# A change to a kernel

A Trainium2 kernel in raw Bass. Each change is traced through the code before it is run; then its result is given, and at the end why.

## The inputs

From the reference program:

~~~python
kernel_name = 'mk_conv_preact_d2_conv_nchw128_1a9ae1'
~~~

The reference program's inputs, by name, type and shape:

~~~text
x: float32 [16, 128, 64, 64]
L0_conv_g_pos: float32 [3, 128, 128, 3, 3]
L0_conv_g_neg: float32 [3, 128, 128, 3, 3]
L0_conv_bias: float32 [128]
L0_conv_input_factor: float32 []
L0_conv_output_factor: float32 []
L1_conv_Wq: float32 [64, 128]
L1_conv_Wk: float32 [64, 128]
L1_conv_Wv: float32 [64, 128]
L1_conv_B: float32 [64, 64]
L1_conv_Wm: float32 [128, 64]
~~~

## The kernel

This version passes the check below. Parts that the changes do not touch are left out, as marked.

~~~python
from contextlib import ExitStack
import concourse.bass as bass
from concourse import mybir
ALU = mybir.AluOpType
ACT = mybir.ActivationFunctionType
F32 = mybir.dt.float32
F16 = mybir.dt.float16
I16 = mybir.dt.int16
P = 128
B, H, W = 16, 64, 64
NP = 3
IC = 64
GROUP = 4
EPS = 1e-5
ROWS = 16
NG = H // ROWS
PX = ROWS * W
HALF = PX // 2
TILES = ROWS // 4
HPX = 2 * PX
HALVES = 2
STEPS = HALVES * NP
SLOTS = 6 * STEPS
RING = 4
# ... lines 25 to 40 stand in the diff
X_MOMENTS = 15
COMBINE = (20, 0)
DOUBLE = (17, 35)
RESIDUAL = (23, 8)
BIAS = (17, 32)
X1_STATS = (26, 31, 8, 9)
X1_SPREAD = 12
X1_GROUP = 15
LOW = (28, 33, 8, 11)
X1_MOMENTS = 15
LEVEL = (17, 19, 20, 24)
QUANTISE = (18, 20, 21, 25)
SQUARE = (19, 21, 24, 26)
CUBIC = (20, 22, 27, 33)
TRANSFORM = (26, 29, 3, 11)
HIGH = (30, 32, 6, 14)
LAST_ORDER = (("keys_values", 0), ("keys_values", 1), ("sums", 0), ("keys_values", 2), ("sums", 1),
              ("keys_values", 3), ("queries", 0), ("sums", 2), ("queries", 1), ("sums", 3), ("queries", 2),
              ("mix", 0), ("queries", 3), ("mix", 1), ("mix", 2), ("mix", 3))
LEVELS = 127.0
C = 0.6 / LEVELS
ALPHA = 0.1 * C * C
WSCALE = 64.0
STEP = 2.0 ** -8
CSCALE = 4.0
PRODUCTS = 6
KAPPA = C * 0.01 / STEP / CSCALE
CLIP = 16.0 / STEP
ROOT = (KAPPA * ALPHA) ** 0.5
def conv_layers_kernel(nc, x, g_pos, g_neg, bias, in_factor, out_factor, Wq, Wk, Wv, Bm, Wm, out):
    x_v = x.rearrange("b c h w -> c b (h w)")
    out_v = out.rearrange("b c h w -> c b (h w)")
    gp_v = g_pos.rearrange("i o c y x -> o i (c y x)")
    gn_v = g_neg.rearrange("i o c y x -> o i (c y x)")
    ctx = ExitStack()
    with ctx:
        def sb(name, shape, dt=F32):
            return ctx.enter_context(nc.sbuf_tensor(name, shape, dt))
        def sem(name):
            return ctx.enter_context(nc.semaphore(name))
        xr = [sb(f"xr{i}", [P, H * W]) for i in range(RING)]
        f = sb("f", [P, H + 2, W])
        T = sb("T", [P, 2, 3, H // 4, 2, W], F16)
        shared = sb("shared", [P, NP * 4 * 3 * P + 4 * 3 * P])
        y2 = [shared[:, k * PX:(k + 1) * PX] for k in range(2)]
        pieces = [shared[:, 4 * PX + k * HALF:4 * PX + (k + 1) * HALF] for k in range(4)]
        t32 = sb("t32", [P, 3, TILES, 2, W])
        WH = sb("WH", [P, NP, 3, PRODUCTS, P], F16)
        WL = sb("WL", [P, NP, 3, PRODUCTS, P], F16)
        q16 = [sb(f"q16{i}", [P, PX], I16) for i in range(2)]
# ... lines 91 to 158 left out
        last_pair = ctx.enter_context(nc.psum_tensor("L", [P, 2, HALF], F32))
        L = [last_pair[:, i, :] for i in range(2)]
# ... lines 161 to 171 left out
        consts_made = sem("consts_made")
# ... lines 173 to 219 left out
        totalled = [sem("totalled0"), sem("totalled1")]
        averaged = [sem("averaged0"), sem("averaged1")]
        spread = [sem("spread0"), sem("spread1")]
        grouped = [sem("grouped0"), sem("grouped1")]
        gstats = [sem("gstats0"), sem("gstats1")]
        gmean = [sem("gmean0"), sem("gmean1")]
        gvar = [sem("gvar0"), sem("gvar1")]
        pool_step = [sem("pool_step0"), sem("pool_step1")]
        scale_made = sem("scale_made")
        scale_ready = sem("scale_ready")
        z_scale = sem("z_scale")
        zf_ready = sem("zf_ready")
        z_made = sem("z_made")
        zl_ready = sem("zl_ready")
        zh_ready = sem("zh_ready")
        last_zf = sem("last_zf")
        last_zl = sem("last_zl")
        kv_ready = sem("kv_ready")
        exp_ready = sem("exp_ready")
        ekv_ready = sem("ekv_ready")
        nd_ready = sem("nd_ready")
        den_log = sem("den_log")
        guess_ready = sem("guess_ready")
        rec_ready = sem("rec_ready")
        refined = sem("refined")
        last_ratio = sem("last_ratio")
        q_ready = sem("q_ready")
        q_copied = sem("q_copied")
        weighted = sem("weighted")
        o_ready = sem("o_ready")
        mix_ready = sem("mix_ready")
        evicted = sem("evicted")
        y_added = [sem("y_added0"), sem("y_added1")]
        second_done = sem("second_done")
        def waits_apart(eng, *waits):
            values = [v if isinstance(v, int) else eng.to_reg(v) for _, v in waits]
            eng.wait_ge(consts_made, 1)
            for (s, _), v in zip(waits, values):
                eng.wait_ge(s, v)
        def turn_pair(n):
            return (A[0], A[1], last_pair)[min(n, 2)]
        def turned(n):
            return turn_pair(n)[:, :, :].rearrange("p a n -> p (a n)")[:, 0:PRODUCTS * P]
        def tap_weights(i):
            return gp[:, i * CK:(i + 1) * CK].rearrange("p (c y x) -> p x y c", y=3, x=3)
        PLACE = ((0, 0), (2, 0), (2, 1), (1, 0), (1, 1), (0, 1))
        block = ctx.enter_context(nc.Block())
        def f_rows(q):
            return f[:, 1 + q * ROWS:1 + (q + 1) * ROWS, :].rearrange("p r w -> p (r w)")
        def integers(q):
# ... lines 270 to 276 stand in the diff
            prev2, prev = images[:2]
            last = B - 1 if isinstance(p, int) and p >= B - 1 else None
            if prev2:
                table = TAIL if last and p - 2 == B - 2 else STEADY
                for k, at in enumerate(table[name]):
                    if at == slot + SLOTS:
                        return p - 2, 2, k
            if prev and (images[2] or not last):
                table = TAIL if last and p - 1 == B - 2 else STEADY
                for k, at in enumerate(table[name]):
                    if at == slot:
                        return p - 1, 3, k
            return None
        def phases(eng, phase):
            phase(0, 0, (False, False, True, True))
            phase(1, 1, (False, True, True, True))
            for p in range(2, 2 + RING):
                phase(p, p % RING, (True, True, True, True))
            with eng.Fori(2 + RING, B - 5, RING) as p:
                for k in range(RING):
                    phase(p + k, (2 + k) % RING, (True, True, True, True))
            phase(B - 2, (B - 2) % RING, (True, True, True, True))
            phase(B - 1, (B - 1) % RING, (True, True, True, False))
            phase(B, B % RING, (True, True, False, False))
        @block.sync
        def _(sp):
            def load(image, m, g):
                cols = slice(g * PX, (g + 1) * PX)
                sp.dma_start(xr[m][:, cols].rearrange("p (a n) -> p a n", a=1),
                             x_v[:, bass.ds(image, 1), cols]).then_inc(loaded[g], 16)
            def store(image, m, k):
                if isinstance(image, int) and image == B - 1:
                    sp.wait_ge(second_done, k + 1)
                else:
                    sp.wait_ge(y_added[k % 2], nth(image, 32, 16 * (k // 2) + 15))
                cols = slice(k * PX, (k + 1) * PX)
                sp.dma_start(out_v[:, bass.ds(image, 1), cols],
                             xr[m][:, cols].rearrange("p (a n) -> p a n", a=1)
                             ).then_inc(stored[k], 16)
            for g in range(NG):
                load(0, 0, g)
            for t, src in ((gp, gp_v), (gn, gn_v)):
                sp.dma_start(t[:, 0:CK], src[:, 0, :]).then_inc(g_loaded[0], 16)
            sp.dma_start(inf[:, :], in_factor.partition_broadcast(P)).then_inc(factors_loaded, 16)
            sp.dma_start(bcol[:, :], bias.rearrange("(c a) -> c a", a=1)).then_inc(factors_loaded, 16)
            sp.dma_start(outf[:, :], out_factor.partition_broadcast(P)).then_inc(factors_loaded, 16)
            for i in range(1, NP):
                sp.dma_start(gp[:, i * CK:(i + 1) * CK], gp_v[:, i, :]).then_inc(g_loaded[i], 16)
                sp.dma_start(gn[:, i * CK:(i + 1) * CK], gn_v[:, i, :]).then_inc(g_loaded[i], 16)
            sp.dma_start(wqk_in[0:IC, :], Wq).then_inc(small_loaded, 16)
# ... lines 327 to 337 left out
            def phase(p, m, images):
# ... lines 339 to 342 left out
                if isinstance(p, int) and p == 0:
                    sp.wait_ge(w_turned, 9)
                    sp.wait_ge(sums_made, NP)
                if isinstance(p, int) and p == 1:
                    sp.wait_ge(w_diff, NP)
                    sp.wait_ge(small_turned, 1)
                if nxt and not (isinstance(p, int) and p + 2 >= B):
# ... lines 350 to 356 left out
                if not cur:
                    for k in range(NG):
                        store(p - 1, (m + 3) % RING, k)
            phases(sp, phase)
            for k in range(NG):
                sp.wait_ge(stored[k], 16 * B)
        @block.tensor
        def _(pe):
            def turn_weights(i, y):
                if y == 0:
                    pe.wait_ge(sums_made, i + 1)
                d = tap_weights(i)
                n = i * 3 + y
                if n >= 3:
                    pe.wait_ge(w_done, n)
                bank = turned(n)
                for j in range(PRODUCTS):
                    src = d[:, 0 if j == 0 else 2, y, :] if j in (0, 5) else U[:, i, j - 1, y, :]
                    last = nc.tensor.matmul(bank[:, j * P:(j + 1) * P], src,
                                            (eye4 if j == 5 else ident)[:, :], start=True, stop=True)
                last.then_inc(w_turned, 1)
            def turn_small():
                pe.wait_ge(small_loaded, 16 * 7)
                pe.wait_ge(w_done, 9)
                nc.tensor.transpose(L[0][:, 0:P], wqk_in, ident[:, :])
                nc.tensor.transpose(L[0][:, P:P + IC], wv_in[0:IC, :], ident[0:IC, 0:IC])
                nc.tensor.transpose(L[1][:, 0:P], bm_in, ident[:, :])
                nc.tensor.transpose(L[1][:, P:2 * P], wm_in, ident[:, :]).then_inc(small_turned, 1)
            def taps(bank, plane, parity, h, j, fresh):
                pair, e = PLACE[j]
                tiles = slice(2 * h * TILES, 2 * (h + 1) * TILES)
                out = bank.rearrange("p (t w) -> p t w", w=W)
                for y, lo, hi in ((1, 0, W), (0, 1, W), (2, 0, W - 1)):
                    wh, wl = WH[:, plane, y, j, :], WL[:, plane, y, j, :]
                    th, tl = (T[:, part, pair, tiles, e, y - 1 + lo:y - 1 + hi] for part in range(2))
                    to = out[:, :, lo:hi]
                    nc.tensor.matmul(to, wh, th, start=fresh and y == 1, stop=False, skip_group_check=True)
                    nc.tensor.matmul(to, wh, tl, start=False, stop=False, skip_group_check=True)
                    done = nc.tensor.matmul(to, wl, th, start=False, stop=y == 2, skip_group_check=True)
                return done
            def others_read(p, slots, images):
                prev2, prev, cur, nxt = images
                for slot in slots:
                    if slot == X_GROUP and nxt:
                        pe.wait_ge(gvar[0], nth(p + 1, 1, 0))
                    if slot == X1_GROUP and prev:
                        pe.wait_ge(gvar[1], nth(p - 1, 1, 0))
                second_read(p, slots, images)
            def second_read(p, slots, images):
                for slot in slots:
# ... lines 407 to 413 stand in the diff
                prev2, prev, cur, nxt = images
                h, i = divmod(n, NP)
                if j == 2:
                    if i == 0:
                        pe.wait_ge(th_ready, nth(p, NP * NG, NP * (2 * h + 2) - 1))
                        pe.wait_ge(tl_ready, nth(p, NG, 2 * h + 1))
                    if not prev and h == 0:
                        pe.wait_ge(w_done, 3 * (i + 1))
                    if prev or n:
                        pe.wait_ge(m2_copied, nth(p, STEPS, n - 1))
                    if n:
                        others_read(p, range(6 * n - 6, 6 * n), images)
                    elif prev:
                        earlier = (not (isinstance(p, int) and p <= 2), prev2, True, True)
                        others_read(p - 1, range(SLOTS - 6, SLOTS), earlier)
                if j == 1 and (prev or n >= 2):
                    pe.wait_ge(rounded, nth(p, STEPS, n - 2))
                bank = (low_pair if j in (2, 4) else A[n % 2])[:, j // 3, :]
                done = taps(bank, i, parity, h, j, True)
                if j == 4:
                    done.then_inc(low_ready, 1)
                if j == 3:
                    done.then_inc(mid_ready, 1)
            def outer(p, parity, n, j):
                h, i = divmod(n, NP)
                if j == 0:
                    pe.wait_ge(mid_mixed, nth(p, STEPS, n))
                done = taps(A[n % 2][:, j // 5, :], i, parity, h, j, False)
                if j == 5:
                    done.then_inc(conv_ready, 1)
            def group_stats(which, image):
                pe.wait_ge(spread[which], nth(image, 1, 0))
                nc.tensor.matmul(low_pair[:, which, 0:GROUP + 1], gsum[:, :], gin[which][:, :],
                                 start=True, stop=True).then_inc(grouped[which], 1)
            def project(bank, cols, w, parts=range(3), crossed=False):
                high, low = (t[:, cols * IC:(cols + 1) * IC] for t in wqkv)
                for m in parts:
                    lhsT, rhs = ((high, zh[w]), (low, zh[w]), (high, zl[w]))[m]
                    for h in range(2):
                        src = rhs[:, h * HALF:(h + 1) * HALF]
                        out = bank[h * IC:(h + 1) * IC, :]
                        if crossed:
                            src = rhs.rearrange("p (r c n) -> p c r n", r=2, n=QUART)[:, h]
                            out = by_half(out)
                        last = nc.tensor.matmul(out, lhsT, src, start=m == 0, stop=m == 2, skip_group_check=True)
                return last
            def keys_values(image, k, w):
                pe.wait_ge(zh_ready, nth(image, NG, k))
                if isinstance(image, int) and image == 0 and k == 0:
# ... lines 463 to 468 stand in the diff
                    pe.wait_ge(last_zl, k // 2 + 1)
                elif isinstance(image, int) and image == B - 1:
                    pe.wait_ge(zl_ready, nth(image, 2 * NG, k))
                else:
                    pe.wait_ge(zl_ready, nth(image, 2 * NG, 2 * k + 1))
                project(banks[w][0], 1, w, (2,))
                project(banks[w][1], 2, w, (2,)).then_inc(kv_ready, 1)
            def numerator_denominator(image, k, w):
                waits_apart(pe, (ekv_ready, nth(image, NG, k)))
                for out, src in zip(sums[w], (ek[w], ekv[w])):
                    for c in range(2):
                        for r in range(2):
                            rows = slice(r * IC, (r + 1) * IC)
                            last = nc.tensor.matmul(out[c * IC:(c + 1) * IC, r, :], eb2[rows, rows],
                                                    src[rows, c * QUART:(c + 1) * QUART], start=True, stop=True)
                last.then_inc(nd_ready, 1)
            def queries():
                project(low_pair[:, 0, :], 0, 0, crossed=True).then_inc(q_ready, 1)
            def last_queries(k):
                pe.wait_ge(last_ratio, k + 1)
                project(banks[k][0], 0, k, crossed=True).then_inc(q_ready, 1)
            def mix(w, out):
                for part in range(2):
                    at = slice(part * QUART, (part + 1) * QUART)
                    for r in range(2):
                        rows = slice(r * IC, (r + 1) * IC)
                        for c in range(2):
                            cols = slice(c * IC, (c + 1) * IC)
                            last = nc.tensor.matmul(out[r][cols, at], wmf[rows, cols], rec[w][rows, at],
                                                    start=True, stop=True)
                last.then_inc(mix_ready, 1)
# ... lines 500 to 506 stand in the diff
                        others_read(p, range(6 * n, slot), images)
                    elif slot == 0:
                        pe.wait_ge(m2_copied, nth(p - 1, STEPS, STEPS - 1))
                        others_read(p - 1, range(SLOTS - 6, SLOTS), (True, True, True, False))
                    else:
                        others_read(p, range(slot), images)
                    if X_GROUP == slot and images[3]:
# ... lines 514 to 527 stand in the diff
                for slot in range(SLOTS):
                    n, place = divmod(slot, 6)
                    if cur and place < 4:
                        middle(p, m % 2, n, (2, 4, 1, 3)[place], images)
                    if place >= 4 and n == 0 and prev and cur:
                        outer(p - 1, 1 - m % 2, STEPS - 1, (0, 5)[place - 4])
                    if slot == 1 and not cur:
                        outer(p - 1, 1 - m % 2, STEPS - 1, 0)
                        outer(p - 1, 1 - m % 2, STEPS - 1, 5)
                    if place >= 4 and n > 0 and cur:
                        outer(p, m % 2, n - 1, (0, 5)[place - 4])
                    if not prev and slot in (2, 3, 4, 8, 9, 10):
                        turn_weights(1 + slot // 6, place - 2)
                    if not prev and slot == 13:
                        turn_small()
                    if slot == X_GROUP and nxt:
                        pe.wait_ge(m2_copied, nth(p, STEPS, n))
                        second_read(p, range(6 * n, slot), images)
                        group_stats(0, p + 1)
                    if slot == X1_GROUP and prev:
                        if cur:
                            pe.wait_ge(m2_copied, nth(p, STEPS, n))
                            second_read(p, range(6 * n, slot), images)
                        else:
                            second_read(p, range(slot), images)
                        group_stats(1, p - 1)
                    second_layer(p, slot, images)
                if not cur:
                    for stage, k in LAST_ORDER:
                        if stage == "keys_values":
                            keys_values(p - 1, k, k)
                        elif stage == "sums":
                            numerator_denominator(p - 1, k, k)
                        elif stage == "queries":
                            last_queries(k)
                        else:
                            pe.wait_ge(o_ready, nth(p - 1, NG, k))
                            mix(k, banks[k])
            pe.wait_ge(consts_made, 1)
            group_stats(0, 0)
            for y in range(3):
                turn_weights(0, y)
            phases(pe, phase)
        @block.scalar
        def _(act):
            def high_weights(i):
                for y in range(3):
                    n = 3 * i + y
                    act.wait_ge(w_turned, n + 1)
                    nc.scalar.copy(WH[:, i, y, :, :].rearrange("p j o -> p (j o)"), turned(n)).then_inc(w_high, 1)
# ... lines 578 to 585 left out
            def level(image, m, q):
# ... lines 587 to 589 left out
                if not (isinstance(image, int) and image == 0 and q < 2):
# ... lines 591 to 593 left out
            def cubic(image, q):
                b = q % 2
                act.wait_ge(quantised, nth(image, NG, q))
                if not (isinstance(image, int) and image == 0):
# ... lines 598 to 600 left out
            def rows_high(image, parity, g):
                act.wait_ge(t_ready, nth(image, NG, g))
                if not (isinstance(image, int) and image == 0):
# ... lines 604 to 626 left out
            def channel_stats(which, src, image, q, before):
                if q == 0:
                    if not (isinstance(image, int) and image == 0):
# ... lines 630 to 659 left out
                nc.scalar.copy(m2[:, :, :], low_pair[:, :, :]).then_inc(m2_copied, 1)
            def adc_round(p, n, first):
                h, i = divmod(n, NP)
                act.wait_ge(conv_ready, nth(p, STEPS, n))
                if not first or h:
                    act.wait_ge(first_done if i else summed, nth(p, HALVES, h - 1))
                nc.scalar.copy(u[i].rearrange("p (t k c) -> p k t c", k=4, c=W)[:, 0:4:3],
                               A[n % 2][:, :, :].rearrange("p e (t w) -> p e t w", w=W)).then_inc(rounded, 1)
            def double(p, h):
                act.wait_ge(rounded, nth(p, STEPS, NP * h))
                act.wait_ge(inner_made, nth(p, STEPS, NP * h))
                nc.scalar.activation(u[0], u[0], ACT.Identity, scale=2.0).then_inc(doubled, 1)
            def add_bias(p, m, h):
                xh = xr[m][:, h * HPX:(h + 1) * HPX]
                nc.scalar.activation(xh, xh, ACT.Identity, bias=bcol[:, :]).then_inc(biased, 1)
            def z_high(image, m, k, w):
                if k == 0:
                    act.wait_ge(z_scale, nth(image, 1, 0))
                nc.scalar.activation(zh[w], xr[m][:, k * PX:(k + 1) * PX], ACT.Identity,
                                     bias=bi2[:, :], scale=rs[1][:, :]).then_inc(zh_ready, 1)
            def z_split(image, m, k):
                if k == 0:
                    act.wait_ge(z_scale, nth(image, 1, 0))
                if k or not (isinstance(image, int) and image == 0):
                    act.wait_ge(zl_ready, nth(image, 2 * NG, 2 * k - 1))
                nc.scalar.activation(z32[:, :], xr[m][:, k * PX:(k + 1) * PX], ACT.Identity,
                                     bias=bi2[:, :], scale=rs[1][:, :]).then_inc(z_made, 1)
                act.wait_ge(z_made, nth(image, NG, k))
                if k or not (isinstance(image, int) and image == 0):
                    act.wait_ge(q_ready, nth(image, NG, k - 1))
                nc.scalar.copy(zh[0], z32[:, :]).then_inc(zh_ready, 1)
            def exponent(image, k, w):
                act.wait_ge(kv_ready, nth(image, NG, k))
                nc.scalar.activation(ek[w], banks[w][0], ACT.Exp, scale=1.0 / WSCALE).then_inc(exp_ready, 1)
            def guess(image, k, w):
                act.wait_ge(nd_ready, nth(image, NG, k))
                nc.scalar.activation(by_half(ek[w]), sums[w][0], ACT.Ln).then_inc(den_log, 1)
                act.wait_ge(den_log, nth(image, NG, k))
                nc.scalar.activation(rec[w], ek[w], ACT.Exp, scale=-1.0).then_inc(guess_ready, 1)
            def copy_queries(image, k):
                act.wait_ge(q_ready, nth(image, NG, k))
                nc.scalar.copy(q32, low_pair[:, 0, :]).then_inc(q_copied, 1)
            def evict(image, k):
                act.wait_ge(mix_ready, nth(image, NG, k))
                if k >= 2 or not (isinstance(image, int) and image == 0):
                    act.wait_ge(y_added[k % 2], nth(image, 32, 16 * (k // 2) - 1))
                nc.scalar.activation(y2[k % 2].rearrange("p (r c n) -> p c r n", r=2, n=QUART),
                                     low_pair[:, :, :].rearrange("p c (r n) -> p c r n", r=2), ACT.Identity,
                                     scale=1.0 / WSCALE).then_inc(evicted, 1)
            def second_layer(p, m, slot, images):
# ... lines 710 to 722 stand in the diff
            def phase(p, m, images):
                prev2, prev, cur, nxt = images
                first = not prev
                before, two_before, after = (m + 3) % RING, (m + 2) % RING, (m + 1) % RING
                for slot in range(SLOTS):
                    n, place = divmod(slot, 6)
                    if first and slot == 0:
                        level(0, 0, 3)
                    if first and slot == 1:
                        cubic(0, 3)
                    if place == 0 and n < 2 and prev and cur:
                        adc_round(p - 1, STEPS - 2 + n, False)
                    if not cur and slot in (0, 2):
                        adc_round(p - 1, STEPS - 2 + slot // 2, False)
                    if place == 0 and n >= 2 and cur:
                        adc_round(p, n - 2, first)
                    if place == 2 and cur:
                        copy_m2(p, n, first)
                    second_layer(p, m, slot, images)
                    if first and slot in (3, 9):
                        high_weights(1 + slot // 9)
                    if first and slot == 14:
                        small_weights()
                    if nxt and slot in X_STATS:
                        q = X_STATS.index(slot)
                        stats_x(p + 1, after, q, (0, p + 1, q - 1) if q else (1, p - 1, 1) if prev else (0, p, 3))
                    if not cur and slot == X1_STATS[2]:
                        last_stats(before)
                    if prev and cur and slot in X1_STATS[2:]:
                        q = X1_STATS.index(slot)
                        stats_x1(p - 1, before, q,
                                 (1, p - 1, 2) if q == 3 else (0, p + 1, 3) if nxt else (1, p - 1, 1))
                    if cur and slot in X1_STATS[:2]:
                        q = X1_STATS.index(slot)
                        stats_x1(p, m, q, (1, p, 0) if q else (1, p - 1, 3) if prev else (0, p + 1, 3))
                    if cur and slot in DOUBLE:
                        double(p, DOUBLE.index(slot))
                    if cur and slot in BIAS:
                        add_bias(p, m, BIAS.index(slot))
                    if cur and slot in HIGH[2:]:
                        rows_high(p, m % 2, HIGH.index(slot))
                    if nxt and slot in LEVEL:
                        level(p + 1, after, LEVEL.index(slot))
                    if nxt and slot in SQUARE:
                        cubic(p + 1, SQUARE.index(slot))
                    if nxt and slot in HIGH[:2]:
                        rows_high(p + 1, 1 - m % 2, HIGH.index(slot))
                if not cur and prev:
                    z_high(p - 1, before, 0, 0)
                    z_high(p - 1, before, 1, 1)
# ... lines 773 to 780 left out
            act.wait_ge(consts_made, 1)
# ... lines 782 to 797 left out
        def _(dve):
# ... lines 799 to 876 left out
            def group_moments(which, image):
# ... lines 878 to 880 left out
                waits_apart(dve, (gstats[which], nth(image, 1, 0)))
# ... lines 882 to 893 left out
            def mixed(p, slot):
# ... lines 895 to 897 left out
                return () if isinstance(p, int) and p == 0 else (p - 1, STEPS - 1)
            def transform(image, g, mixed):
                dve.wait_ge(f_ready, nth(image, NG, min(g + 1, NG - 1)))
                if not (isinstance(image, int) and image == 0 and g == 0):
                    dve.wait_ge(th_ready, nth(image, NP * NG, NP * g - 1))
                    dve.wait_ge(tl_ready, nth(image, NG, g - 1))
                if mixed:
                    dve.wait_ge(mid_mixed, nth(mixed[0], STEPS, mixed[1]))
# ... lines 906 to 933 left out
            def mix_middle(p, n, images):
# ... lines 935 to 945 left out
                elif prev:
# ... lines 947 to 983 left out
                nc.vector.tensor_scalar(u[2], u[2], CLIP, -CLIP, ALU.min, ALU.max).then_inc(clipped_last, 1)
                dve.wait_ge(summed, nth(p, HALVES, h))
                dve.wait_ge(clipped_last, nth(p, HALVES, h))
                nc.vector.tensor_tensor(u[1], u[1], u[2], ALU.add).then_inc(combined, 1)
                dve.wait_ge(combined, nth(p, HALVES, h))
                dve.wait_ge(biased, nth(p, HALVES, h))
                nc.vector.scalar_tensor_tensor(out=xh, in0=u[1], scalar=fin[:, :], in1=xh, op0=ALU.mult, op1=ALU.add
                                               ).then_inc(first_done, 1)
            def last_residual(m):
                p, h = B - 1, 1
                dve.wait_ge(rounded, nth(p, STEPS, NP * h + 2))
                dve.wait_ge(inner_made, nth(p, STEPS, NP * h + 2))
                dve.wait_ge(summed, nth(p, HALVES, h))
                dve.wait_ge(biased, nth(p, HALVES, h))
                for c in range(2):
                    cols = slice(c * PX, (c + 1) * PX)
                    xh = xr[m][:, (2 + c) * PX:(3 + c) * PX]
                    nc.vector.tensor_scalar(u[2][:, cols], u[2][:, cols], CLIP, -CLIP, ALU.min, ALU.max
                                            ).then_inc(clipped_last if c else tail_part, 1)
                    if c:
                        dve.wait_ge(clipped_last, nth(p, HALVES, h))
                    else:
                        dve.wait_ge(tail_part, 1)
                    nc.vector.tensor_tensor(u[1][:, cols], u[1][:, cols], u[2][:, cols], ALU.add
                                            ).then_inc(combined if c else tail_part, 1)
                    if c:
                        dve.wait_ge(combined, nth(p, HALVES, h))
                    else:
                        dve.wait_ge(tail_part, 2)
                    nc.vector.scalar_tensor_tensor(out=xh, in0=u[1][:, cols], scalar=fin[:, :], in1=xh,
                                                   op0=ALU.mult, op1=ALU.add).then_inc(first_done if c else tail_part, 1)
            def last_sums(m):
                count = 1.0 * PX
                dve.wait_ge(first_done, HALVES * B)
                for h in range(2):
                    at = 3 * PX + h * HALF
                    nc.vector.bn_stats(hst[:, h, :], xr[m][:, at:at + HALF]).then_inc(tail_stats, 1)
                dve.wait_ge(tail_stats, 2)
                nc.vector.bn_aggr(hmv[:, :], hst[:, 0:2, :].rearrange("p a b -> p (a b)")).then_inc(tail_stats, 1)
                dve.wait_ge(tail_stats, 3)
                nc.vector.tensor_scalar(hch[:, :], hmv[:, 0:1], shift[1][:, :], None, ALU.add).then_inc(tail_stats, 1)
                dve.wait_ge(tail_stats, 4)
                nc.vector.tensor_scalar(moments[1][:, 0, 3:4], hch[:, :], count, None, ALU.mult).then_inc(tail_moments, 1)
                nc.vector.scalar_tensor_tensor(out=hmv[:, 0:1], in0=hch[:, :], scalar=hch[:, :], in1=hmv[:, 1:2],
                                               op0=ALU.mult, op1=ALU.add).then_inc(tail_stats, 1)
                dve.wait_ge(tail_stats, 5)
                nc.vector.tensor_scalar(moments[1][:, 1, 3:4], hmv[:, 0:1], count, None, ALU.mult).then_inc(tail_moments, 1)
                dve.wait_ge(tail_moments, 2)
            def weighted_values(image, k, w):
                dve.wait_ge(exp_ready, nth(image, NG, k))
# ... lines 1034 to 1039 stand in the diff
                nc.vector.tensor_tensor(sums[w][0], sums[w][0], by_half(rec[w]), ALU.mult).then_inc(rec_ready, 1)
                dve.wait_ge(rec_ready, nth(image, NG, k))
                nc.vector.scalar_tensor_tensor(out=by_half(rec[w]), in0=sums[w][0], scalar=2.0, in1=by_half(rec[w]),
                                               op0=ALU.subtract, op1=ALU.mult).then_inc(refined, 1)
                dve.wait_ge(refined, nth(image, NG, k))
                dve.wait_ge(weighted, nth(image, NG, k))
                nc.vector.scalar_tensor_tensor(out=by_half(rec[w]), in0=sums[w][1], scalar=-1.0 / WSCALE,
                                               in1=by_half(rec[w]), op0=ALU.mult, op1=ALU.mult).then_inc(o_ready, 1)
            def last_ratio_of(k):
                image = B - 1
                dve.wait_ge(guess_ready, nth(image, NG, k))
                nc.vector.tensor_tensor(sums[k][0], sums[k][0], by_half(rec[k]), ALU.mult).then_inc(rec_ready, 1)
                dve.wait_ge(rec_ready, nth(image, NG, k))
                nc.vector.scalar_tensor_tensor(out=by_half(rec[k]), in0=sums[k][0], scalar=2.0, in1=by_half(rec[k]),
                                               op0=ALU.subtract, op1=ALU.mult).then_inc(refined, 1)
                dve.wait_ge(refined, nth(image, NG, k))
                nc.vector.tensor_tensor(by_half(rec[k]), sums[k][1], by_half(rec[k]), ALU.mult).then_inc(last_ratio, 1)
            def last_gate(k):
                dve.wait_ge(q_ready, nth(B - 1, NG, k))
                dve.wait_ge(last_ratio, k + 1)
                nc.vector.scalar_tensor_tensor(out=rec[k], in0=banks[k][0], scalar=-1.0 / WSCALE, in1=rec[k],
                                               op0=ALU.mult, op1=ALU.mult).then_inc(o_ready, 1)
            def second_residual(image, m, k, w):
                dve.wait_ge(mix_ready, nth(image, NG, k))
                for h in range(2):
                    xh = xr[m][:, k * PX:(k + 1) * PX].rearrange("p (r c n) -> p c r n", r=2, n=QUART)[:, h]
                    last = nc.vector.scalar_tensor_tensor(out=xh, in0=by_half(banks[w][h]), scalar=1.0 / WSCALE,
                                                          in1=xh, op0=ALU.mult, op1=ALU.add)
                last.then_inc(second_done, 1)
            def last_z_low(image, m, k):
                z32 = (t32[:, :, :, :, :].rearrange("p j t e w -> p (j t e w)")[:, 0:PX],
                       duo_flat[:, 0:PX])[k // 2]
                dve.wait_ge(z_scale, nth(image, 1, 0))
                nc.vector.tensor_scalar(z32, xr[m][:, k * PX:(k + 1) * PX], rs[1][:, :], bi2[:, :],
                                        ALU.mult, ALU.add).then_inc(last_zf, 1)
                dve.wait_ge(last_zf, k // 2 + 1)
                dve.wait_ge(zh_ready, nth(image, NG, k))
                nc.vector.tensor_tensor(zl[k], z32, zh[k], ALU.subtract).then_inc(last_zl, 1)
            def second_layer(p, m, slot, images):
                at = second("KV_DVE", p, slot, images)
                if at:
                    weighted_values(at[0], at[2], 0)
                at = second("SUMS_DVE", p, slot, images)
                if at:
                    ratio(at[0], at[2], 0)
            def phase(p, m, images):
                prev2, prev, cur, nxt = images
                first = not prev
                before, two_before = (m + 3) % RING, (m + 2) % RING
                for slot in range(SLOTS):
# ... lines 1090 to 1105 left out
                    if cur and slot in TRANSFORM[2:]:
                        g = TRANSFORM.index(slot)
                        transform(p, g, mixed(p, slot))
# ... lines 1109 to 1129 left out
                    if nxt and slot in TRANSFORM[:2]:
                        transform(p + 1, TRANSFORM.index(slot), mixed(p, slot))
# ... lines 1132 to 1170 left out
        def _(pool):
# ... lines 1172 to 1187 left out
            nc.gpsimd.memset(mhalf[:, :], -0.5).then_inc(consts_made, 1)
            pool.wait_ge(consts_made, 1)
# ... lines 1190 to 1194 left out
            def inverse_std(which, image):
                s = pool_step[which]
                waits_apart(pool, (gvar[which], nth(image, 1, 0)))
# ... lines 1198 to 1200 left out
            def scale_x(image):
                inverse_std(0, image)
                pool.wait_ge(pool_step[0], nth(image, 2, 1))
                if not (isinstance(image, int) and image == 0):
# ... lines 1205 to 1208 left out
                waits_apart(pool, (scale_made, nth(image, 1, 0)))
                nc.gpsimd.tensor_scalar(bi1[:, :], gmv[0][:, 0:1], sc1[:, :], -1.0, ALU.mult, ALU.mult
                                        ).then_inc(scale_ready, 1)
            def scale_z(image):
                inverse_std(1, image)
                waits_apart(pool, (pool_step[1], nth(image, 2, 1)))
                nc.gpsimd.tensor_scalar(bi2[:, :], gmv[1][:, 0:1], rs[1][:, :], -1.0, ALU.mult, ALU.mult
                                        ).then_inc(z_scale, 1)
            def z_rest(image, k):
                for h in range(2):
                    cols = slice(h * HALF, (h + 1) * HALF)
                    waits_apart(pool, (zh_ready, nth(image, NG, k)))
                    nc.gpsimd.tensor_tensor(zl[0][:, cols], z32[:, cols], zh[0][:, cols], ALU.subtract
                                            ).then_inc(zl_ready, 1)
            def z_low(image, m, k, w):
                for h in range(2):
                    c = 2 * k + h
                    done = 2 * (k // 2) + h
                    if done == 0:
                        waits_apart(pool, (z_scale, nth(image, 1, 0)))
                    else:
                        waits_apart(pool, (zl_ready, nth(image, 2 * NG, done - 1)))
# ... lines 1231 to 1237 left out
            def rows_low(image, parity, g):
                for pair in range(3):
                    waits_apart(pool, (th_ready, nth(image, NP * NG, NP * g + pair)))
# ... lines 1241 to 1245 left out
            def add_mix(image, m, k):
                waits_apart(pool, (evicted, nth(image, NG, k)))
                nc.gpsimd.dma_start(xr[m][:, k * PX:(k + 1) * PX], y2[k % 2], accum_op=ALU.add
                                    ).then_inc(y_added[k % 2], 16)
            def second_layer(p, m, slot, images):
                at = second("Z_POOL", p, slot, images)
                if at:
                    z_rest(at[0], at[2])
                at = second("ADD_POOL", p, slot, images)
                if at:
                    add_mix(at[0], (m + at[1]) % RING, at[2])
            def phase(p, m, images):
                prev2, prev, cur, nxt = images
                before, two_before = (m + 3) % RING, (m + 2) % RING
                for slot in range(SLOTS):
# ... lines 1261 to 1298 left out
~~~

## The check

Each version is built for the chip and then run in the instruction-level simulator with its race detector on. The run must end, and the outputs must be finite and agree with the reference within bounds. A version can fail by a data race, a semaphore race, a deadlock, NaN or inf, wrong values, a read of memory that it has not written, or a refusal by the build. The simulator fills memory that was never written with NaN and refuses most reads of bytes that still belong to an earlier tile.

## Change 1, to the kernel above

~~~diff
--- before.py
+++ after.py
@@ -25,16 +25,16 @@
 KV_PE = (21, 32, 39, 45)
 SUMS_PE = (22, 33, 40, 46)
 KV_ACT = (21, 32, 39, 44)
-MIX_ACT = (32, 40, 44, 57)
 SUMS_ACT = (23, 34, 41, 45)
+MIX_ACT = SUMS_ACT[1:] + (59,)
 Z_ACT = (18, 25, 35, 41)
 KV_DVE = (22, 33, 40, 46)
 SUMS_DVE = (24, 35, 42, 49)
 Z_POOL = (18, 25, 35, 42)
-ADD_POOL = (35, 42, 49, 59)
-TAIL = {"KV_PE": (20, 26, 32, 36), "SUMS_PE": (22, 28, 34, 38), "MIX_PE": (26, 32, 36, 39),
-        "KV_ACT": (20, 26, 32, 36), "SUMS_ACT": (22, 28, 34, 43), "MIX_ACT": (26, 32, 36, 46), "Z_ACT": (18, 23, 29, 35),
-        "KV_DVE": (21, 27, 33, 36), "SUMS_DVE": (23, 29, 35, 44), "Z_POOL": (18, 23, 29, 35), "ADD_POOL": (27, 33, 37, 48)}
+ADD_POOL = (35, 42, 49, 60)
+TAIL = {"KV_PE": (20, 26, 32, 36), "SUMS_PE": (22, 28, 34, 38), "MIX_PE": (28, 34, 38, 39),
+        "KV_ACT": (20, 26, 32, 36), "SUMS_ACT": (22, 28, 34, 43), "MIX_ACT": (28, 34, 43, 46), "Z_ACT": (18, 23, 29, 35),
+        "KV_DVE": (21, 27, 33, 36), "SUMS_DVE": (23, 29, 35, 44), "Z_POOL": (18, 23, 29, 35), "ADD_POOL": (29, 35, 44, 48)}
 X_STATS = (0, 2, 4, 6)
 X_SPREAD = 9
 X_GROUP = 14
@@ -270,7 +270,7 @@
             return q16[q % 2][:, :].bitcast(F16)
         def nth(image, per_image, m, back=0):
             return image * per_image + (m + 1 - back * per_image)
-        STEADY = {"KV_PE": KV_PE, "SUMS_PE": SUMS_PE, "MIX_PE": KV_PE[1:] + (KV_PE[0] + SLOTS,),
+        STEADY = {"KV_PE": KV_PE, "SUMS_PE": SUMS_PE, "MIX_PE": SUMS_PE[1:] + (SUMS_PE[0] + SLOTS,),
                   "KV_ACT": KV_ACT, "SUMS_ACT": SUMS_ACT, "MIX_ACT": MIX_ACT, "Z_ACT": Z_ACT,
                   "KV_DVE": KV_DVE, "SUMS_DVE": SUMS_DVE, "Z_POOL": Z_POOL, "ADD_POOL": ADD_POOL}
         def second(name, p, slot, images):
@@ -407,7 +407,7 @@
                     at = second("MIX_PE", p, slot, images)
                     if at:
                         pe.wait_ge(evicted, nth(at[0], NG, at[2]))
-                    at = second("SUMS_PE", p, slot, images)
+                    at = second("KV_PE", p, slot, images)
                     if at:
                         pe.wait_ge(q_copied, nth(at[0], NG, at[2]))
             def middle(p, parity, n, j, images):
@@ -463,6 +463,8 @@
                     pe.wait_ge(small_done, 1)
                 if w:
                     pe.wait_ge(rounded, STEPS * B)
+                elif k or not (isinstance(image, int) and image == 0):
+                    pe.wait_ge(o_ready, nth(image, NG, k - 1))
                 project(banks[w][0], 1, w, (0, 1))
                 project(banks[w][1], 2, w, (0, 1))
                 if isinstance(image, int) and image == B - 1 and k % 2 == 0:
@@ -500,7 +502,9 @@
             def second_layer(p, slot, images):
                 n, place = divmod(slot, 6)
                 values, mixed, summed_up = (second(name, p, slot, images) for name in ("KV_PE", "MIX_PE", "SUMS_PE"))
-                if mixed or summed_up:
+                if values or mixed:
+                    if mixed:
+                        pe.wait_ge(consts_made, 1)
                     assert not images[2] or 2 <= place < 5
                     if images[2]:
                         pe.wait_ge(m2_copied, nth(p, STEPS, n))
@@ -514,14 +518,13 @@
                         pe.wait_ge(gvar[0], nth(p + 1, 1, 0))
                     if X1_GROUP == slot and images[1]:
                         pe.wait_ge(gvar[1], nth(p - 1, 1, 0))
-                if mixed:
-                    pe.wait_ge(o_ready, nth(mixed[0], NG, mixed[2]))
                 if values:
                     keys_values(values[0], values[2], 0)
+                    queries()
                 if mixed:
+                    waits_apart(pe, (o_ready, nth(mixed[0], NG, mixed[2])))
                     mix(0, (low_pair[:, 0, :], low_pair[:, 1, :]))
                 if summed_up:
-                    queries()
                     numerator_denominator(summed_up[0], summed_up[2], 0)
             def phase(p, m, images):
                 prev2, prev, cur, nxt = images
@@ -710,13 +713,13 @@
                 at = second("KV_ACT", p, slot, images)
                 if at:
                     exponent(at[0], at[2], 0)
+                    copy_queries(at[0], at[2])
                 at = second("MIX_ACT", p, slot, images)
                 if at:
                     evict(at[0], at[2])
                 at = second("SUMS_ACT", p, slot, images)
                 if at:
                     guess(at[0], at[2], 0)
-                    copy_queries(at[0], at[2])
                 at = second("Z_ACT", p, slot, images)
                 if at:
                     z_split(at[0], (m + at[1]) % RING, at[2])
@@ -1034,6 +1037,7 @@
                 nc.vector.scalar_tensor_tensor(out=ekv[w], in0=banks[w][1], scalar=1.0 / WSCALE, in1=ek[w],
                                                op0=ALU.mult, op1=ALU.mult).then_inc(ekv_ready, 1)
             def ratio(image, k, w):
+                dve.wait_ge(den_log, nth(image, NG, k))
                 dve.wait_ge(q_copied, nth(image, NG, k))
                 nc.vector.tensor_tensor(sums[w][1], sums[w][1], by_half(q32), ALU.mult).then_inc(weighted, 1)
                 dve.wait_ge(guess_ready, nth(image, NG, k))
~~~

### Trace

1. Hunks in order.
 - Tables: `MIX_ACT` becomes (34, 41, 45, 59); `ADD_POOL` ends at 60; TAIL moves MIX_PE, MIX_ACT and ADD_POOL later.
 - `STEADY["MIX_PE"]` becomes (33, 40, 46, 58).
 - `second_read` waits `q_copied` for KV_PE slots.
 - `keys_values` gains an `o_ready` wait for w = 0.
 - PE `second_layer`: `queries()` follows `keys_values`; mix moves beside sums; extra `consts_made` waits.
 - ACT: `copy_queries` moves behind `exponent`.
 - DVE: `ratio` gains a `den_log` wait.

2. Slot legality. `assert not images[2] or 2 <= place < 5` now covers KV and MIX. STEPS = 6, SLOTS = 36. KV steady 21, 32, 39→3, 45→9 have places 3, 2, 3, 3; MIX 33, 40→4, 46→10, 58→22 have places 3, 4, 4, 4. TAIL in phase B-1: KV 20, 26, 32 have place 2; MIX 28, 34 have place 4. The assert holds.

3. `low_pair` ownership. Does mix overwrite queries before ACT has copied them? At slot 21 queries(0) writes `low_pair[:, 0, :]`; at slot 22 mix(3) of the image before runs `others_read(p, range(18, 22))`. Slot 21 is in KV_PE, so `pe.wait_ge(q_copied, ...)` is issued. Pairs 32/33, 3/4 and 9/10 fall into the same group of six slots likewise. The next `middle` with j == 2 reads slots 6n-6..6n and waits both `q_copied` and `evicted`. Before queries, `m2_copied(p, n)` is waited. Slots 14 and 15 for group_stats contain no KV or MIX entry, and their own `second_read` covers earlier slots. No PSUM conflict here.

4. Removed `o_ready` wait ahead of `keys_values`. Who still protects `banks[0]`, which probably shares PSUM with `sums[0]` (definitions left out)? The new `elif` waits `o_ready` at nth(image, 4, k-1). For image 1, k = 0 this is 4, all of image 0; for k = 2 it is 6. `o_ready(k-1)` follows `weighted` and `refined` on DVE, thus `guess_ready`, `den_log` and `nd_ready` too. Image 0, k = 0 is excused and has `small_done`. The last image with w = 0 has only k = 0 and waits for 60, image 14 complete. w > 0 keeps `rounded`.

5. `q32` and `ek`. copy_queries(k) now runs earlier: can it overwrite `q32` while ratio(k-1) reads it? ACT waits `q_ready(k)`, signalled after PE passed `o_ready(k-1)`; DVE waited `weighted` before that. exponent(k) rewriting `ek[0]` waits `kv_ready(k)`, behind the same wait, so guess(k-1) has finished with it.

6. mix(k-1) reads `rec[0]` after keys_values(k). The next writer is guess(k), which waits `nd_ready(k)`. PE issues mix(k-1), then numerator_denominator(k), in the same slot; the Trainium skill's TensorE page states that MATMULs complete in program order. So `nd_ready(k)` covers mix's reads. Whether `rec` shares bytes with `ekv` or `q32` is in left-out lines; nothing printed says it does.

7. `ratio`. Formerly `q_copied` followed guess on ACT, implying `nd_ready`. Now `q_copied` precedes the sums. The added `den_log` wait comes after the Ln read of `sums[w][0]`, which itself waited `nd_ready`; so the DVE write to `sums[w][1]` finds finished sums and no concurrent ACT read of that pair. The following Exp reads SBUF `ek` only.

8. Deadlock, steady state. k = 2: ACT evicts at 45→9, PE mixes at 46→10. Does ACT wait on PE while PE waits on ACT? PE slot 10 needs m2_copied(p, 1), done at ACT slot 8; `q_copied(3)`, done at ACT slot 8 after KV_PE slot 9; and `o_ready(2)` from DVE slot 6, fed by ACT guess at slot 5. None is beyond ACT slot 9. Then guess(3) in ACT slot 9 waits `nd_ready(3)`, also PE slot 10. PE slot 9 itself needs only m2_copied from ACT slot 8, issued ahead of exponent there. k = 3: PE 58, ACT 59, Pool 60; PE waits for eviction at slot 60.

9. Other steady orders. KV k = 1 at 32 waits ratio(0), DVE 24; k = 2 at 39, DVE 35; k = 3 at 45, DVE 42; next image at 57, DVE 49. Evict k = 2 at 45 needs add k = 0 at 35; evict k = 1 next image at 77 needs add k = 3 at 60. z_split's `q_ready(k-1)` arrives earlier than before.

10. Tail, phase B-1. Image B-3 leaves KV at 3, 9 and MIX at 4, 10, 22; image B-2 uses KV 20, 26, 32 and MIX 28, 34. `second` returns one match per name; these slots do not coincide. At ACT slot 22 guess(0) precedes evict(3) at 23: PE slot 22 issues mix then sums without waiting for that eviction, so no cycle. Slot 28 mix(0) has `q_copied(1)` from ACT 26, and `o_ready(0)` from DVE 23.

11. Tail, phase B. Slot 0: `m2_copied(B-1, 5)`, others_read over slots 30..35 gives q_copied(2), evicted(1). Slot 2: mix(2) reads slot 0's q_copied(3), then sums(3). Slot 3: mix(3) waits evicted(2), ACT slot 7, and o_ready(3), DVE slot 8, fed by guess(3) at ACT slot 7. ACT slot 7 evicts k = 2 first, whose mix PE issued at slot 2, with add k = 0 from Pool 29. ACT's `adc_round` at slot 2 needs `conv_ready` from PE slot 1. No cycle; ACT slot 10 evicts k = 3, and slot 15's second_read waits for it.

12. Operands and semaphores. No new operand or matmul form appears. All waits are monotone counts at already used images; `consts_made` was waited at PE start.

13. Weighing. The riskiest accesses are mix(k-1) reading `rec[0]` late, closed by `nd_ready(k)` after mix on PE, and keys_values reuse of the banks, closed by the new `o_ready` wait. The remaining doubt is aliasing in left-out definitions. Forecast: the version should pass.

Verdict before the run: it passes the check (chance of passing: 80 in 100).

### Result

The version passed the check. It also gave the right result on a Trainium2 chip.

## Why change 1 passed

A near version failed with a data race:

~~~text
PsumBankConflict: PSUM bank conflict (core 0): DVE READ(L) and the earlier Activation READ(L) both use PSUM bank 6, partitions 0-31, and nothing orders them: the earlier instruction is Activation instruction #148 and engine DVE is only synchronized with Activation instructions through #142.
Prior Instruction I-7524 : ACT Activation wait:S[nd_ready]>=2 out=[dt.float32@shared_set+4096:[[6144, 128], [1, 512]]] in=[dt.float32@L_set:[[1024, 128], [512, 2], [1, 256]], 0, 1, 0] func=ActivationFunctionType.Ln  update:S[den_log]++1
[cut]
~~~

From that version to this one:

~~~diff
--- before.py
+++ after.py
@@ -504,4 +504,6 @@
                 values, mixed, summed_up = (second(name, p, slot, images) for name in ("KV_PE", "MIX_PE", "SUMS_PE"))
                 if values or mixed:
+                    if mixed:
+                        pe.wait_ge(consts_made, 1)
                     assert not images[2] or 2 <= place < 5
                     if images[2]:
@@ -521,5 +523,5 @@
                     queries()
                 if mixed:
-                    pe.wait_ge(o_ready, nth(mixed[0], NG, mixed[2]))
+                    waits_apart(pe, (o_ready, nth(mixed[0], NG, mixed[2])))
                     mix(0, (low_pair[:, 0, :], low_pair[:, 1, :]))
                 if summed_up:
@@ -1036,4 +1038,5 @@
                                                op0=ALU.mult, op1=ALU.mult).then_inc(ekv_ready, 1)
             def ratio(image, k, w):
+                dve.wait_ge(den_log, nth(image, NG, k))
                 dve.wait_ge(q_copied, nth(image, NG, k))
                 nc.vector.tensor_tensor(sums[w][1], sums[w][1], by_half(q32), ALU.mult).then_inc(weighted, 1)
~~~

The tightest place is PSUM tensor `L`, read by two engines. The move of `copy_queries` from behind `guess` to behind `exponent` on ACT means `q_copied` no longer comes after the Ln. In the old order, `ratio`'s wait on `q_copied` also put DVE behind `nd_ready` and behind the Ln that ACT had issued earlier.

The near version has the moved copy but lacks `dve.wait_ge(den_log, nth(image, NG, k))` in `ratio`. Its message names the pair: ACT's Ln, waiting `nd_ready` >= 2 and incrementing `den_log`, reads `L`; a DVE read of `L` in the same bank 6 is ordered only after an earlier ACT instruction. The first `ratio` operation reads `sums[w][1]` after `q_copied` alone, and likely is that DVE read. The PSUM page gives the rule: two engines on one bank and quadrant at once collide, reads against reads included.

The added wait closes this, because `den_log` is raised by the Ln itself, and the Ln waited for `nd_ready`. The later `Exp` reads only `ek` and writes `rec`, so it does not touch that bank.

The accumulation into the key and value banks is guarded separately by the new `o_ready` wait in `keys_values`.

The trace in hindsight. The forecast was right. Step 7 decided it: it saw that the moved copy lost the `nd_ready` ordering and that `den_log` restores it. Its "no concurrent ACT read of that pair" is what the near message tests.



Step 4 assumed that `banks[0]` and `sums[0]` share PSUM, and step 6 left the aliasing of `rec` open; both rested on left-out lines. The pass shows no conflict from either in the simulator.

To carry over. When a copy that raises a semaphore moves ahead of other work on its in-order engine, list every wait on that semaphore that also relied on the work it used to follow, PSUM reads by two engines included.
